# A change to a kernel

A Trainium2 kernel in raw Bass. Each change is traced through the code before it is run; then its result is given, and at the end why.

## The inputs

From the reference program:

~~~python
kernel_name = 'mk_adaln_ffn_d1_seqx_r4_6548fc'
_drawn_inputs = setup_inputs
def setup_inputs(seed: int=0):
    np.random.seed(seed)
    _w = jnp.asarray
    def _rec_inputs():
        import jax
        import jax.numpy as jnp
        _rk = jax.random.key(seed)
        x = -0.000125 + 0.9999 * jax.random.normal(jax.random.fold_in(_rk, 1), (2, 1024, 256), jnp.float32)
        _lenS = 1024 - jax.random.randint(jax.random.fold_in(_rk, 7), (2,), 0, max(1, 1024 // 4) + 1, jnp.int32)
        _lenS2 = 1024 - jax.random.randint(jax.random.fold_in(_rk, 8), (2,), 0, max(1, 1024 // 4) + 1, jnp.int32)
        cond_512 = 0.00782532 + 1.00527 * jax.random.normal(jax.random.fold_in(_rk, 11), (2, 128), jnp.float32)
        return (x, cond_512)
    x, cond_512 = _rec_inputs()
    def _L0_cond_setup():
        import jax, jax.numpy as jnp
        import numpy as np
        IN_DIM = 256
        OUT_DIM = 256
        MU_DIM = 128
        K = 30
        key = jax.random.key(seed)
        k1, k2, k3, k4, k5 = jax.random.split(key, 5)
        B, S = (16, 512)
        x = jax.random.normal(k1, (B, S, IN_DIM), dtype=jnp.float32)
        mu = jax.random.normal(k2, (B, MU_DIM), dtype=jnp.float32)
        W_dec = jax.random.normal(k3, (MU_DIM, (IN_DIM + 1) * K), dtype=jnp.float32) / np.sqrt(MU_DIM)
        b_dec = jax.random.normal(k4, ((IN_DIM + 1) * K,), dtype=jnp.float32) * 0.01
        V = jax.random.normal(k5, (K, OUT_DIM), dtype=jnp.float32) / np.sqrt(K)
        return {'x': x, 'mu': mu, 'W_dec': W_dec, 'b_dec': b_dec, 'V': V}
    _L0_cond_all = _L0_cond_setup()
    _L0_cond_in = {k: v for k, v in _L0_cond_all.items() if k in ('W_dec', 'b_dec', 'V')}
    del _L0_cond_all
    def _L0_ffn_setup():
        import jax, jax.numpy as jnp
        import numpy as np
        E = 8
        K = 2
        D = 256
        H = 256
        B, T = (2, 256)
        key = jax.random.key(seed)
        ks = jax.random.split(key, 6)
        s = 0.02
        return {'x': jax.random.normal(ks[0], (B, T, D), dtype=jnp.float32), 'gate_w': jax.random.normal(ks[1], (E, D), dtype=jnp.float32) * s, 'lb_bias': jnp.zeros((E,), dtype=jnp.float32), 'w1': jax.random.normal(ks[2], (E, H, D), dtype=jnp.float32) * s, 'w2': jax.random.normal(ks[3], (E, D, H), dtype=jnp.float32) * s, 'cfc': jax.random.normal(ks[4], (H, D), dtype=jnp.float32) * s, 'cproj': jax.random.normal(ks[5], (D, H), dtype=jnp.float32) * s}
    _L0_ffn_all = _L0_ffn_setup()
    _L0_ffn_in = {k: v for k, v in _L0_ffn_all.items() if k in ('gate_w', 'lb_bias', 'w1', 'w2', 'cfc', 'cproj')}
    del _L0_ffn_all
    return {'x': x, 'cond_512': cond_512, 'L0_cond_W_dec': _L0_cond_in['W_dec'], 'L0_cond_b_dec': _L0_cond_in['b_dec'], 'L0_cond_V': _L0_cond_in['V'], 'L0_ffn_gate_w': _L0_ffn_in['gate_w'], 'L0_ffn_lb_bias': _L0_ffn_in['lb_bias'], 'L0_ffn_w1': _L0_ffn_in['w1'], 'L0_ffn_w2': _L0_ffn_in['w2'], 'L0_ffn_cfc': _L0_ffn_in['cfc'], 'L0_ffn_cproj': _L0_ffn_in['cproj']}
def setup_inputs(seed=0):
    import zlib
    import numpy as np
    out = dict(_drawn_inputs(seed))
    spreads = {'L0_ffn_lb_bias': (0.0, 0.294)}
    factors = {'L0_cond_b_dec': 2.934}
    for name, (base, spread) in spreads.items():
        noise = np.random.default_rng([zlib.crc32(name.encode()), seed]).standard_normal(out[name].shape)
        drawn = base * np.exp(spread * noise) if base else spread * noise
        out[name] = jnp.asarray(drawn.astype(out[name].dtype))
    for name, factor in factors.items():
        out[name] = (out[name] * factor).astype(out[name].dtype)
    return out
~~~

## The kernel

This version passes the check below. Parts that the changes do not touch are left out, as marked.

~~~python
from contextlib import ExitStack
import concourse.bass as bass
from concourse import mybir
F32 = mybir.dt.float32
F32R = mybir.dt.float32r
F16 = mybir.dt.float16
I32 = mybir.dt.int32
ALU = mybir.AluOpType
ACT = mybir.ActivationFunctionType
X_AXIS = mybir.AxisListType.X
P = 128
BATCH, SEQ, D = 2, 1024, 256
N = BATCH * SEQ
E, H = 8, 256
MU, RANK = 128, 30
KD = D // P
CH = 512
NC = N // CH
CT = CH // P
G = 2
GN = N // G
GJ = GN // P
GC = NC // G
GT = (2 * GN + E * (P - 1)) // P
NT = G * GT
# ... lines 26 to 37 stand in the diff
    _at += _width
PACK = _at
F16_TRI, F16_ONES, F16_IOTA, F16_TILE, F16_PACK = 0, P, 2 * P, 3 * P, 3 * P + GT + GT % 2
def build_moe(nc, mu, small, small16, wdec, xT, xrows, experts, out):
    rows_dram = [nc.dram_tensor(f"cond_rows{g}", (GN, D), F32, kind="Internal").ap() for g in range(G)]
    y_dram = [nc.dram_tensor(f"expert_rows{g}", ((GT + 1) * P, D), F32, kind="Internal").ap() for g in range(G)]
    rows_v = [a.rearrange("(n t p) d -> n p t d", t=2, p=P) for a in rows_dram]
    y_v = [a.rearrange("(n t p) d -> n p t d", t=2, p=P) for a in y_dram]
    xrows_v = xrows.rearrange("(j p) d -> p j d", p=P)
    with ExitStack() as ctx:
        def sb(name, shape, dt=F32):
# ... lines 49 to 55 stand in the diff
        xo = sb("x_then_o", [P, NC, KD, CH])
        xo_hi = sb("xo_hi", [P, NC, KD, CH], F32R)
        xo_lo = sb("xo_lo", [P, NC, KD, CH], F32R)
# ... lines 59 to 71 stand in the diff
        lg = sb("logits", [P, G, GJ, E])
        biased = sb("biased", [P, 2, GJ, E])
        best = sb("best", [P, 2, GJ])
        score = sb("score", [P, GJ, E])
        top_score = sb("top_score", [P, GJ])
        sel = sb("sel", [P, G, 2, GJ, E])
        mask16 = sb("mask16", [P, G, GJ, E], F16)
# ... lines 79 to 95 left out
        gate_s = sb("gate_s", [P, G, GJ * E])
# ... lines 97 to 103 left out
        STAGE = (at + RING * 2 * D - N // P * D) // EW
        stage = [wreg[:, N // P * D + (STAGE - 1 - n) * EW:N // P * D + (STAGE - n) * EW] for n in range(STAGE)]
        fin_xo = xo[:, :, :, :].rearrange("p c k n -> p (c k n)")
        fin_at = N // P * D
        fin_fit = (RANK * (D + 1) - fin_at) // (2 * D)
        def fin(g, j, c):
            if g == 0:
# ... lines 111 to 117 stand in the diff
        ones = pack16[:, F16_ONES:F16_ONES + P]
        iota_lane = pack16[:, F16_IOTA:F16_IOTA + P]
        iota_tile = pack16[:, F16_TILE:F16_TILE + GT]
        ident = col("ident")
        bank = [ctx.enter_context(nc.psum_tensor(f"bank{i}", [P, 512], F32)) for i in range(8)]
        route_ps = bank[0:2]
        pair_ps = bank[2:4]
        cond_ps = bank[4:8]
        x_ps, z_ps, ht_ps, y_ps = bank[4:8]
        out_ps = bank[6:8]
# ... lines 128 to 138 stand in the diff
        fin_loaded = [sem(f"fin_loaded{j}") for j in range(GJ)]
        out_written = sem("out_written")
        decoded = sem("decoded")
        param_done = sem("param_done")
# ... lines 143 to 149 left out
        xt_done = sem("xt_done")
        z_done = sem("z_done")
        htr_done = sem("htr_done")
# ... lines 153 to 159 stand in the diff
        rows_copied = sem("rows_copied")
        relu_done = sem("relu_done")
        sh_hi = sem("sh_hi")
# ... lines 163 to 165 left out
        sigmoid_done = sem("sigmoid_done")
        x_lo = sem("x_lo")
        gate_lo = sem("gate_lo")
        ut_ready = sem("ut_ready")
        cw_lo = sem("cw_lo")
        bias_ready = sem("bias_ready")
# ... lines 172 to 174 left out
        lg_ready = sem("lg_ready")
# ... lines 176 to 178 left out
        squared = sem("squared")
        sh_lo = sem("sh_lo")
# ... lines 181 to 184 left out
        out_ready = sem("out_ready")
        x_lo_pool = sem("x_lo_pool")
        w_lo = sem("w_lo")
# ... lines 188 to 194 stand in the diff
        assert GT % 2 == 1 and 0 < LOOPS and NT % 2 == 0 and GJ * 2 * 256 == NC * KD * CH
        def for_pairs(engine, body):
            for q in range(HEAD):
                body(q, q % RING, q // RING)
            with engine.Fori(0, LOOPS) as i:
                for q0 in range(HEAD, HEAD + RING):
                    body(RING * i + q0, q0 % RING, i + q0 // RING)
# ... lines 202 to 209 left out
        def _(sp):
            sp.dma_start(mu_sb[:, :], mu).then_inc(mu_loaded, 16)
            for n in range(WG):
                g = WG - 1 - n
                lo, hi = g * WK * (D + 1), min((g + 1) * WK, RANK) * (D + 1)
                sp.dma_start(wreg[:, lo:hi], wdec[:, lo:hi]).then_inc(wdec_loaded[n], 16)
                if n == 3:
# ... lines 217 to 224 stand in the diff
                    first = (N // P * D + (STAGE - 1 - n) * EW) // (WK * (D + 1))
                    sp.wait_ge(decoded, WG - first)
                else:
                    sp.wait_ge(w_hi, n - STAGE + 1)
                    sp.wait_ge(w_lo, n - STAGE + 1)
                e = (n + E) % (E + 1)
                sp.dma_start(stage[n % STAGE], experts[e]).then_inc(stage_loaded[n % STAGE], 16)
                if n == STAGE:
                    sp.wait_ge(decoded, WG)
                    sp.dma_start(acc, xrows_v).then_inc(xrows_loaded, 16)
            def write_y(g, q, r, n, written=None):
                sp.wait_ge(y_copied, n)
# ... lines 237 to 247 left out
            sp.wait_ge(edge_written, 16)
            write_y(0, BOUNDARY, BOUNDARY % RING, BOUNDARY + 1)
            write_all(1, BOUNDARY + 1, NQ)
            for g in range(G):
                for j in range(GJ):
                    sp.wait_ge(out_ready, g * GJ + j + 1)
                    t0 = (g * GJ + j) * P
                    sp.dma_start(out[t0:t0 + P, :], fin(g, j, 1)).then_inc(out_written, 16)
            sp.wait_ge(out_written, 16 * G * GJ)
        @block.gpsimd
        def _(pool):
# ... lines 259 to 276 left out
            for q in range(NQ):
                for t in range(2):
                    s = 2 * q + t
                    g = s // GT
                    if s == 0:
# ... lines 282 to 289 stand in the diff
                        out=xs[:, q % RING, t, :], out_offset=None, in_=rows_dram[g],
                        in_offset=bass.IndirectOffsetOnAxis(ap=token_of[:, s:s + 1], axis=0),
                    ).then_inc(gathered[q % RING], 16)
                if q >= BOUNDARY + 6 and pending:
                    if pending[0] == (0, 0):
                        for r in range(RING):
                            pool.wait_ge(y_written[r], writes(r, BOUNDARY + 1))
                        pool.wait_ge(token_done, G)
                        pool.wait_ge(rows_done, G * GJ // 2)
                        pool.wait_ge(o_lo, NC)
# ... lines 300 to 309 left out
        def _(pe):
            mm = nc.tensor.matmul
            def split_product(dst, terms):
                last = None
                for n, ((s_hi, s_lo), (m_hi, m_lo)) in enumerate(terms):
                    mm(dst, s_hi, m_hi, start=(n == 0), stop=False)
                    mm(dst, s_hi, m_lo, start=False, stop=False)
                    last = mm(dst, s_lo, m_hi, start=False, stop=(n == len(terms) - 1))
                return last
            pe.wait_ge(mu_loaded, 16)
# ... lines 320 to 342 stand in the diff
                if c < DVE_X:
                    pe.wait_ge(x_lo, c + 1)
                else:
# ... lines 346 to 355 stand in the diff
                               cw_hl[:, b, 1, k * D + m * P:k * D + (m + 1) * P]),
                              (xo_hi[:, c, k, :], xo_lo[:, c, k, :])) for k in range(KD)]
                    split_product(cond_ps[n % 4][:, :], terms).then_inc(cond_done, 1)
            def logits(g):
                pe.wait_ge(gate_hi, 1)
                pe.wait_ge(gate_lo, 1)
                for j in range(GJ):
                    c, t = (g * GJ + j) // CT, (g * GJ + j) % CT
                    if t == 0:
                        pe.wait_ge(o_lo, c + 1)
                    n = 0
                    for k in range(KD):
                        for part in (xo_hi, xo_lo):
                            last = mm(route_ps[g][:, j * 2 * E:(j + 1) * 2 * E],
                                      part[:, c, k, t * P:(t + 1) * P],
                                      gate_hl[:, k, :, :].rearrange("p e s -> p (e s)"),
                                      start=(n == 0), stop=(n == 2 * KD - 1))
                            n += 1
                last.then_inc(logits_done, 1)
            def rows(g):
                for n in range(g * GJ // 2, (g + 1) * GJ // 2):
                    if n < 2:
# ... lines 378 to 383 stand in the diff
                            last = nc.tensor.transpose(pair_ps[n % 2][:, t * D + k * P:t * D + (k + 1) * P],
                                                       xo[:, c, k, tt * P:(tt + 1) * P], ident)
                    last.then_inc(rows_done, 1)
            def counts(g):
                pe.wait_ge(mask_ready, g + 1)
                cnt = route_ps[g][:, 0:GJ * E]
                flat = mask16[:, g, :, :].rearrange("p j e -> p (j e)")
                mm(cnt, tri, flat, start=True, stop=False)
                for j in range(GJ - 1):
                    later = GJ - 1 - j
                    mm(route_ps[g][:, (j + 1) * E:GJ * E].rearrange("p (j e) -> p j e", e=E), ones,
                       mask16[:, g, j:j + 1, :].to_broadcast([P, later, E]),
                       start=False, stop=(j == GJ - 2))
                mm(route_ps[g][:, GJ * E:(GJ + 1) * E], ones, msum16[:, g, :],
                   start=True, stop=True).then_inc(counts_done, 1)
            def tokens(g):
                for n in range(2 * GJ):
                    pe.wait_ge(onehot_ready, g * (2 * GJ + 1) + n + 2)
                    last = mm(route_ps[g][:, 0:GT], oh_lane[:, n, :], oh_token[:, n, :],
                              start=(n == 0), stop=(n == 2 * GJ - 1))
                last.then_inc(token_done, 1)
            def w_part(e, part, layer, k, m=None):
                lo = layer * KD * H + k * D
                return w_hl[:, e, part, lo:lo + D] if m is None else w_hl[:, e, part, lo + m * P:lo + (m + 1) * P]
            def shared_first(c):
                if c == 0:
                    pe.wait_ge(w_hi, 1)
                    pe.wait_ge(w_lo, 1)
# ... lines 412 to 420 stand in the diff
                    split_product(pair_ps[n % 2][:, :], terms).then_inc(sh1_done, 1)
            def shared_second(c):
                pe.wait_ge(sh_hi, KD * (c + 1))
                pe.wait_ge(sh_lo, KD * (c + 1))
                for v in range(2):
                    n = 2 * c + v
                    if n < 2:
                        pe.wait_ge(o_ready, KD * NC)
# ... lines 429 to 433 left out
                    for t in range(2):
                        at_ = (2 * v + t) * P
                        terms = [((sh_hl[:, 0, k, at_:at_ + P], sh_hl[:, 1, k, at_:at_ + P]),
                                  (w_part(E, 0, 1, k), w_part(E, 1, 1, k))) for k in range(KD)]
                        last = split_product(out_ps[n % 2][:, t * D:(t + 1) * D], terms)
                    last.then_inc(sh2_done, 1)
# ... lines 440 to 456 stand in the diff
                return w_hl[:, bass.ds(e, 1), part, lo:lo + D]
            def transpose_x(r, n_gathered):
                pe.wait_ge(gathered[r], 32 * n_gathered)
                for t in range(2):
                    for k in range(KD):
                        last = nc.tensor.transpose(x_ps[:, (t * KD + k) * P:(t * KD + k + 1) * P],
                                                   xs[:, r, t, k * P:(k + 1) * P], ident)
                last.then_inc(xt_done, 1)
            def first_layer(experts_, q):
                pe.wait_ge(xs_lo, q + 1)
                pe.wait_ge(squared, KD * GAP + q)
                for t in range(2):
                    terms = [((xs_hl[:, 0, t, k, :], xs_hl[:, 1, t, k, :]),
                              (dyn_w(experts_[t], 0, 0, k), dyn_w(experts_[t], 1, 0, k))) for k in range(KD)]
                    last = split_product(z_ps[:, t * H:(t + 1) * H], terms)
                last.then_inc(z_done, 1)
            def second_layer(experts_, q):
# ... lines 474 to 476 left out
                for t in range(2):
                    terms = [((ht_hl[:, 0, t, k, :], ht_hl[:, 1, t, k, :]),
                              (dyn_w(experts_[t], 0, 1, k), dyn_w(experts_[t], 1, 1, k))) for k in range(KD)]
                    last = split_product(y_ps[:, t * D:(t + 1) * D], terms)
                last.then_inc(yps_done, 1)
            def transpose_h(q):
                pe.wait_ge(squared, KD * GAP + q + 1)
                for t in range(2):
                    for k in range(KD):
                        last = nc.tensor.transpose(ht_ps[:, (t * KD + k) * P:(t * KD + k + 1) * P],
                                                   hid[:, t * H + k * P:t * H + (k + 1) * P], ident)
                last.then_inc(htr_done, 1)
            pe.wait_ge(w_lo, E + 1)
            pe.wait_ge(o_ready, KD * NC)
            pe.wait_ge(acc_ready, 2 * GAP)
# ... lines 492 to 497 left out
            def tile_pair(q, slot, turn, now, before):
                first_layer(now, q)
                if not is_last(q):
                    transpose_x((slot + 1) % RING, turn + (slot + 1) // RING + 1)
                if not is_first(q):
                    second_layer(before, q - 1)
                transpose_h(q)
            owner_regs = [pe.alloc_register(f"owner{n}") for n in range(2 * max(HEAD, RING + 1))]
# ... lines 506 to 512 stand in the diff
                for u in range(RING):
                    q0 = HEAD + u
                    tile_pair(RING * i + q0, q0 % RING, i + q0 // RING, experts_of[u + 1], experts_of[u])
            experts_of = load_experts(TAIL[0] - 1, len(TAIL) + 1)
            for u, q in enumerate(TAIL):
                tile_pair(q, q % RING, q // RING, experts_of[u + 1], experts_of[u])
# ... lines 519 to 523 left out
        def _(act):
            copy = nc.scalar.activation
            def split_x(c):
                act.wait_ge(x_loaded[c], 16)
                copy(xo_hi[:, c, :, :], xo[:, c, :, :], ACT.Copy).then_inc(x_hi, 1)
            def split_w(n):
                e = (n + E) % (E + 1)
                act.wait_ge(stage_loaded[n % STAGE], 16 * (n // STAGE + 1))
                copy(w_hl[:, e, 0, :], stage[n % STAGE], ACT.Copy).then_inc(w_hi, 1)
            def split_o(c):
                act.wait_ge(o_ready, KD * (c + 1))
                copy(xo_hi[:, c, :, :], xo[:, c, :, :], ACT.Copy).then_inc(o_hi, 1)
# ... lines 536 to 547 stand in the diff
                    act.wait_ge(squared, n_squared)
                copy(relu[:, :], ps[:, :], ACT.Relu).then_inc(relu_done, 1)
            def split_shared(c, m, n):
                act.wait_ge(squared, n + 1)
# ... lines 552 to 600 stand in the diff
                act.wait_ge(xt_done, q + 1)
                if not is_first(q):
                    act.wait_ge(z_done, q)
                copy(xs_hl[:, 0, :, :, :].rearrange("p t k n -> p (t k n)"), x_ps[:, :], ACT.Copy).then_inc(xs_hi, 1)
            def split_ht(q):
# ... lines 606 to 608 left out
                copy(ht_hl[:, 0, :, :, :].rearrange("p t k n -> p (t k n)"), ht_ps[:, :], ACT.Copy).then_inc(ht_hi, 1)
            def copy_y(q, slot, turn):
# ... lines 611 to 613 left out
                copy(y_sb[:, slot, :, :].rearrange("p t d -> p (t d)"), y_ps[:, :], ACT.Copy).then_inc(y_copied, 1)
            UNITS = KD * GAP
            def tile_pair(q, slot, turn):
                relu_unit(z_ps, z_done, q + 1, q + UNITS)
                if not is_last(q):
                    split_xs(q + 1)
                if not is_first(q):
                    copy_y(q - 1, (slot - 1) % RING, turn if slot else turn - 1)
                split_ht(q)
            split_xs(0)
            for_pairs(act, tile_pair)
            copy_y(LAST, LAST % RING, LAST // RING)
            for c in range(GAP, NC):
                for m in range(KD):
                    n = KD * c + m
                    relu_unit(pair_ps[n % 2], sh1_done, n + 1, n + NQ)
                    split_shared(c, m, n + NQ)
        @block.vector
        def _(dve):
            tt, ts, stt, red = (nc.vector.tensor_tensor, nc.vector.tensor_scalar,
                                nc.vector.scalar_tensor_tensor, nc.vector.tensor_reduce)
            steps = [0]
            def step(ins):
                ins.then_inc(route_step, 1)
                steps[0] += 1
                dve.wait_ge(route_step, steps[0])
            def split_x(c):
                dve.wait_ge(x_hi, c + 1)
                tt(xo_lo[:, c, :, :], xo[:, c, :, :], xo_hi[:, c, :, :].bitcast(F32), ALU.subtract).then_inc(x_lo, 1)
            def add_bias(c):
                b = c * CH // SEQ
                for m in range(KD):
                    dve.wait_ge(cond_done, KD * c + KD)
                    ts(xo[:, c, m, :], cond_ps[(KD * c + m) % 4][:, :], bias[:, m, b:b + 1], None,
                       ALU.add).then_inc(o_ready, 1)
# ... lines 649 to 673 stand in the diff
                        ALU.add).then_inc(mask_ready, 1)
            def place_experts(g):
                dve.wait_ge(counts_done, g + 1)
                step(ts(ntile_i[:, :], route_ps[g][:, GJ * E:(GJ + 1) * E], 1.0 / P,
                        (P - 1) / P - (P - 1) / (2 * P), ALU.mult, ALU.add))
                step(nc.vector.tensor_copy(scan[:, 0, 4:], ntile_i[:, :]))
                for n, d in enumerate((1, 2, 4)):
                    step(tt(scan[:, n + 1, 4:], scan[:, n, 4:], scan[:, n, 4 - d:4 + E - d], ALU.add))
                ends = scan[:, 3, 4:]
                step(tt(scan[:, 1, 4:], ends, scan[:, 0, 4:], ALU.subtract))
            def place_slots(g):
                step(stt(slot_e[:, :, :], scan[:, 1, 4:].unsqueeze(1).to_broadcast([P, GJ, E]), float(P),
                         route_ps[g][:, 0:GJ * E].rearrange("p (j e) -> p j e", e=E), ALU.mult, ALU.add))
                step(tt(picked[:, :, :, :].rearrange("p c j e -> p c (j e)"),
                        sel[:, g, :, :, :].rearrange("p c j e -> p c (j e)"),
                        slot_e[:, :, :].rearrange("p j e -> p (j e)").unsqueeze(1).to_broadcast([P, 2, GJ * E]),
                        ALU.mult))
                step(red(slot[:, :, :], picked[:, :, :, :], X_AXIS, ALU.add))
                step(ts(tile_i[:, :, :], slot[:, :, :], 1.0 / P, -(P - 1) / (2 * P), ALU.mult, ALU.add))
                step(nc.vector.tensor_copy(tile_f[:, :, :], tile_i[:, :, :]))
                step(stt(lane_f[:, :, :], tile_f[:, :, :], -float(P), slot[:, :, :], ALU.mult, ALU.add))
            def one_hot_tiles(g):
                if g:
                    dve.wait_ge(token_done, g)
                step(tt(oh_tile[:, :, :], iota_tile.unsqueeze(1).to_broadcast([P, 2 * GJ, GT]),
                        tile_f[:, :, :].rearrange("p c j -> p (c j)").unsqueeze(2).to_broadcast([P, 2 * GJ, GT]),
                        ALU.is_equal))
                token = col("token")
                tt(oh_token[:, :, :].rearrange("p (c j) n -> p c j n", c=2),
                   oh_tile[:, :, :].rearrange("p (c j) n -> p c j n", c=2),
                   token.unsqueeze(1).unsqueeze(3).to_broadcast([P, 2, GJ, GT]), ALU.mult).then_inc(onehot_ready, 1)
            def one_hot_lanes(first, end):
                for n in range(first, end):
                    ts(oh_lane[:, n, :], iota_lane, lane_f[:, n // GJ, n % GJ:n % GJ + 1], None,
                       ALU.is_equal).then_inc(onehot_ready, 1)
            def owners(g):
                step(tt(owner_cmp[:, :, :],
                        pack[0:1, COL["tile_no"][0]:COL["tile_no"][1]].unsqueeze(2).to_broadcast([1, GT, E]),
                        scan[0:1, 3, 4:].unsqueeze(1).to_broadcast([1, GT, E]), ALU.is_ge))
                step(red(owner_f[:, :], owner_cmp[:, :, :], X_AXIS, ALU.add))
                step(ts(owner[:, g * GT:(g + 1) * GT], owner_f[:, :], float(E - 1), None, ALU.min))
                step(ts(slot_i[:, g, :, :], slot[:, :, :], float(g * P), None, ALU.add))
            def token_ids(g):
                dve.wait_ge(token_done, g + 1)
                nc.vector.tensor_copy(token_of[:, g * GT:(g + 1) * GT], route_ps[g][:, 0:GT]).then_inc(token_ready, 1)
            def weights(g):
                dve.wait_ge(sigmoid_done, g + 1)
# ... lines 721 to 728 left out
            def square(ps, n, n_free, free):
# ... lines 730 to 732 left out
                stt(hid[:, :], ps[:, :], 0.0, relu[:, :], ALU.max, ALU.mult).then_inc(squared, 1)
            def shared_unit(c, m, n, n_free, free):
                square(pair_ps[(KD * c + m) % 2], n, n_free, free)
                dve.wait_ge(sh_hi, KD * c + m + 1)
                tt(sh_hl[:, 1, m, :], hid[:, :], sh_hl[:, 0, m, :].bitcast(F32), ALU.subtract).then_inc(sh_lo, 1)
            def add_shared(n):
                dve.wait_ge(xrows_loaded, 16)
                dve.wait_ge(sh2_done, n + 1)
                tt(acc[:, 2 * n:2 * n + 2, :], out_ps[n % 2][:, :].rearrange("p (t d) -> p t d", d=D),
# ... lines 742 to 807 stand in the diff
                tt(xs_hl[:, 1, :, :, :].rearrange("p t k n -> p (t k n)"), x_ps[:, :],
                   xs_hl[:, 0, :, :, :].rearrange("p t k n -> p (t k n)").bitcast(F32), ALU.subtract)\
                    .then_inc(xs_lo, 1)
            def split_ht(q):
                dve.wait_ge(ht_hi, q)
                tt(ht_hl[:, 1, :, :, :].rearrange("p t k n -> p (t k n)"), ht_ps[:, :],
# ... lines 814 to 829 left out
            def combine(g, j):
                dve.wait_ge(fin_loaded[j], 32 * (g + 1))
                stt(fin(g, j, 0), fin(g, j, 0), wgt[:, g, 0, j:j + 1], acc[:, g * GJ + j, :],
                    ALU.mult, ALU.add).then_inc(half_ready, 1)
                dve.wait_ge(half_ready, g * GJ + j + 1)
                stt(fin(g, j, 1), fin(g, j, 1), wgt[:, g, 1, j:j + 1], fin(g, j, 0),
                    ALU.mult, ALU.add).then_inc(out_ready, 1)
# ... lines 837 to 850 left out
def kernel(x, cond_512, L0_cond_W_dec, L0_cond_b_dec, L0_cond_V, L0_ffn_gate_w, L0_ffn_lb_bias,
           L0_ffn_w1, L0_ffn_w2, L0_ffn_cfc, L0_ffn_cproj):
    import numpy as np
    import concourse.bacc as bacc
    from concourse.bass_utils import run_bass_kernel_spmd
    def arr(a):
        return np.asarray(a)
    rows = arr(x).reshape(N, D)
# ... lines 859 to 873 stand in the diff
    put("ident", np.eye(P, dtype=np.float32))
    small16 = np.zeros((P, F16_PACK), np.float16)
    small16[:, F16_TRI:F16_TRI + P] = np.triu(np.ones((P, P), np.float16), 1)
    small16[:, F16_ONES:F16_ONES + P] = 1
    small16[:, F16_IOTA:F16_IOTA + P] = np.arange(P)
    small16[:, F16_TILE:F16_TILE + GT] = np.arange(GT)
# ... lines 880 to 893 left out
~~~

## The check

Each version is built for the chip and then run in the instruction-level simulator with its race detector on. The run must end, and the outputs must be finite and agree with the reference within bounds. A version can fail by a data race, a semaphore race, a deadlock, NaN or inf, wrong values, a read of memory that it has not written, or a refusal by the build. The simulator fills memory that was never written with NaN and refuses most reads of bytes that still belong to an earlier tile. The race detector takes semaphore waits and drains, with what follows from them, as order. Queue order serves between TensorE's matmuls and transposes, except in the row-tile case below; on another engine it does not order a compute instruction's write after an earlier compute instruction's read, whatever the distance. It also counts as data races, when nothing orders them, two engines on one PSUM bank and 32-partition quadrant, reads included; two matmuls from different row tiles of one tiling mode into one bank and quadrant; and two Pool instructions in which different Q7 cores both read or both write the same 16 partitions, the cores being counted from each operand's start partition. A wait on an engine's compute instruction covers its earlier compute instructions. Most reads of SBUF or PSUM bytes last written under another tensor's name are refused, padding included.

## Change 1, to the kernel above

~~~diff
--- before.py
+++ after.py
@@ -26,12 +26,14 @@
 NQ = NT // 2
 RING = 3
 LANE = 32
-WK = P // LANE
+WK = 4
 WG = -(-RANK // WK)
+MUZ = 2 * LANE - 1
+ORING = 4
 EW = KD * H + KD * D
 BIG = 3.0e38
 _WIDTHS = [("gate", KD * E), ("lb", E), ("rank_score", E), ("token", GJ), ("tile_no", GT),
-           ("b_dec", D + 1), ("ident", P), ("V", D)]
+           ("b_dec", D + 1), ("ident", P), ("V", BATCH * D)]
 COL, _at = {}, 0
 for _name, _width in _WIDTHS:
     COL[_name] = (_at, _at + _width)
@@ -49,7 +51,7 @@
             return ctx.enter_context(nc.sbuf_tensor(name, shape, dt))
         def sem(name):
             return ctx.enter_context(nc.semaphore(name))
-        mu_sb = sb("mu_sb", [P, LANE])
+        mu_sb = sb("mu_sb", [P, BATCH * MUZ])
         pack = sb("pack", [P, PACK])
         pack16 = sb("pack16", [P, F16_PACK], F16)
         wreg = sb("wdec_region", [P, RANK * (D + 1)])
@@ -59,13 +61,12 @@
         w_hl = sb("w_hl", [P, E + 1, 2, EW], F32R)
         cw_hl = sb("cw_hl", [P, BATCH, 2, KD * D], F32R)
         gate_hl = sb("gate_hl", [P, KD, E, 2], F32R)
-        ut_sb = sb("ut_sb", [RANK, BATCH, D + 1])
+        ut_sb = sb("ut_sb", [P, D + 1])
         bias = sb("bias", [P, KD, BATCH])
-        scratch = sb("scratch", [P, WG * (D + 1)])
-        u_rows = scratch[:, :].rearrange("p (g i) -> p g i", i=D + 1)
+        scratch = sb("scratch", [P, ORING * 2 * D])
+        orow = scratch[:, :].rearrange("p (s t d) -> p s t d", s=ORING, t=2)
         relu = scratch[:, 0:2 * H]
         hid = scratch[:, 2 * H:4 * H]
-        orow = scratch[:, 4 * H:4 * H + 4 * D].rearrange("p (s t d) -> p s t d", s=2, t=2)
         xs_hl = sb("xs_hl", [P, 2, 2, KD, P], F32R)
         ht_hl = sb("ht_hl", [P, 2, 2, KD, P], F32R)
         sh_hl = sb("sh_hl", [P, 2, KD, CH], F32R)
@@ -111,7 +112,7 @@
                 return fin_xo[:, (2 * j + c) * D:(2 * j + c + 1) * D]
             if j < fin_fit:
                 return wreg[:, fin_at + (2 * j + c) * D:fin_at + (2 * j + c + 1) * D]
-            return orow[:, j - fin_fit, c, :]
+            return orow[:, ORING - 2 + j - fin_fit, c, :]
         def col(name, rows=P):
             return pack[0:rows, COL[name][0]:COL[name][1]]
         tri = pack16[:, F16_TRI:F16_TRI + P]
@@ -128,11 +129,10 @@
         small_loaded = sem("small_loaded")
         mu_loaded = sem("mu_loaded")
         wdec_loaded = [sem(f"wdec_loaded{i}") for i in range(WG)]
-        ut_loaded = sem("ut_loaded")
         x_loaded = [sem(f"x_loaded{c}") for c in range(NC)]
         stage_loaded = [sem(f"stage_loaded{i}") for i in range(STAGE)]
         xrows_loaded = sem("xrows_loaded")
-        rows_written = [[sem(f"rows_written{g}{r}") for r in range(2)] for g in range(G)]
+        rows_written = [[sem(f"rows_written{g}{r}") for r in range(ORING)] for g in range(G)]
         gathered = [sem(f"gathered{r}") for r in range(RING)]
         y_written = [sem(f"y_written{r}") for r in range(RING)]
         edge_written = sem("edge_written")
@@ -153,7 +153,6 @@
         yps_done = sem("yps_done")
         x_hi = sem("x_hi")
         gate_hi = sem("gate_hi")
-        u_copied = sem("u_copied")
         cw_hi = sem("cw_hi")
         w_hi = sem("w_hi")
         o_hi = sem("o_hi")
@@ -188,7 +187,8 @@
         DVE_X = 3
         GAP = 2
         LAST = NQ - 1
-        HEAD = 2 + RING
+        COUNTS_AT, TOKENS_AT = 1, 6
+        HEAD = 2 + 2 * RING
         LOOPS = (NQ - HEAD - 1) // RING
         TAIL = range(HEAD + RING * LOOPS, NQ)
         BOUNDARY = (GT - 1) // 2
@@ -217,8 +217,6 @@
                     sp.dma_start(pack[:, :], small).then_inc(small_loaded, 16)
                     sp.dma_start(pack16[:, :], small16).then_inc(small_loaded, 16)
             for c in range(NC):
-                if c == 2:
-                    sp.wait_ge(u_copied, WG)
                 sp.dma_start(xo[:, c, :, :], xT[c]).then_inc(x_loaded[c], 16)
             for n in range(E + 1):
                 if n < STAGE:
@@ -282,8 +280,8 @@
                         pool.wait_ge(w_lo, E + 1)
                     if s % GT == 0:
                         pool.wait_ge(token_ready, g + 1)
-                        for r in range(2):
-                            pool.wait_ge(rows_written[g][r], 16 * (GJ // 4))
+                        for r in range(ORING):
+                            pool.wait_ge(rows_written[g][r], 16 * (GJ // (2 * ORING)))
                     if t == 0 and q >= RING:
                         pool.wait_ge(xt_done, q - RING + 1)
                     nc.gpsimd.indirect_dma_start(
@@ -320,23 +318,28 @@
             for n in range(WG):
                 pe.wait_ge(wdec_loaded[n], 16)
                 g = WG - 1 - n
-                for j in range(min(WK, RANK - g * WK)):
-                    k = g * WK + j
-                    last = mm(bank[g][j * LANE:(j + 1) * LANE, 0:D + 1], mu_sb[:, :],
-                              wreg[:, k * (D + 1):(k + 1) * (D + 1)], start=True, stop=True)
+                ranks = range(g * WK, min((g + 1) * WK, RANK))
+                for k in reversed(ranks):
+                    for b in range(BATCH):
+                        tile = k % 2 * BATCH + b
+                        at_ = b * MUZ + LANE - 1 - k
+                        last = mm(route_ps[0][tile * LANE:(tile + 1) * LANE, 0:D + 1], mu_sb[:, at_:at_ + LANE],
+                                  wreg[:, k * (D + 1):(k + 1) * (D + 1)],
+                                  start=(k >= RANK - 2), stop=(k < 2))
                 last.then_inc(decoded, 1)
             pe.wait_ge(small_loaded, 32)
             pe.wait_ge(ut_ready, 1)
+            v_of = [col("V")[:, b * D:(b + 1) * D] for b in range(BATCH)]
             for b in range(BATCH):
                 for h in range(KD):
-                    last = mm(pair_ps[b][:, h * D:(h + 1) * D], ut_sb[:, b, h * P:(h + 1) * P], col("V", RANK),
+                    last = mm(pair_ps[b][:, h * D:(h + 1) * D], ut_sb[:, h * P:(h + 1) * P], v_of[b],
                               start=True, stop=True)
                 last.then_inc(param_done, 1)
-                if b == 0:
-                    for m in range(KD):
-                        last = mm(cond_ps[0][:, m * BATCH:(m + 1) * BATCH],
-                                  col("V", RANK)[:, m * P:(m + 1) * P], ut_sb[:, :, D], start=True, stop=True)
-                    last.then_inc(param_done, 1)
+            for m in range(KD):
+                for b in range(BATCH):
+                    last = mm(cond_ps[3][:, m * BATCH + b:m * BATCH + b + 1], v_of[b][:, m * P:(m + 1) * P],
+                              ut_sb[:, D:D + 1], start=True, stop=True)
+            last.then_inc(param_done, 1)
             def cond(c):
                 b = c * CH // SEQ
                 pe.wait_ge(x_hi, c + 1)
@@ -346,10 +349,10 @@
                     pe.wait_ge(x_lo_pool, c + 1 - DVE_X)
                 pe.wait_ge(cw_hi, b + 1)
                 pe.wait_ge(cw_lo, b + 1)
-                if c == 0:
-                    pe.wait_ge(bias_ready, 1)
                 for m in range(KD):
                     n = KD * c + m
+                    if n == 3:
+                        pe.wait_ge(bias_ready, 1)
                     if n >= 4:
                         pe.wait_ge(o_ready, n - 3)
                     terms = [((cw_hl[:, b, 0, k * D + m * P:k * D + (m + 1) * P],
@@ -378,6 +381,8 @@
                         pe.wait_ge(cw_lo, n + 1)
                     else:
                         pe.wait_ge(rows_copied, n - 1)
+                    if n in (GJ // 2, GJ // 2 + 1):
+                        pe.wait_ge(squared, n - GJ // 2 + 1)
                     for t in range(2):
                         c, tt = (2 * n + t) // CT, (2 * n + t) % CT
                         for k in range(KD):
@@ -412,9 +417,9 @@
                 pe.wait_ge(o_lo, c + 1)
                 for m in range(KD):
                     n = KD * c + m
-                    if n < 2:
-                        pe.wait_ge(rows_copied, G * GJ // 2)
-                    else:
+                    if c < GAP:
+                        pe.wait_ge(rows_copied, (c + 1) * GJ // 2)
+                    if n >= 2:
                         pe.wait_ge(squared, (n - 1) if n < KD * GAP + 2 else (n - 1) + NQ)
                     terms = [((w_part(E, 0, 0, k, m), w_part(E, 1, 0, k, m)),
                               (xo_hi[:, c, k, :], xo_lo[:, c, k, :])) for k in range(KD)]
@@ -440,17 +445,16 @@
             for c in range(GC + 1):
                 cond(c)
             logits(0)
+            rows(0)
             for c in range(GC + 1, NC):
                 cond(c)
-            rows(0)
             counts(0)
-            logits(1)
-            rows(1)
             shared_first(0)
             tokens(0)
             shared_second(0)
+            logits(1)
+            rows(1)
             shared_first(1)
-            counts(1)
             shared_second(1)
             def dyn_w(e, part, layer, k):
                 lo = layer * KD * H + k * D
@@ -506,7 +510,9 @@
             experts_of = load_experts(0, HEAD)
             for q in range(HEAD):
                 tile_pair(q, q % RING, q // RING, experts_of[q], experts_of[q - 1])
-                if q == HEAD - 2:
+                if q == COUNTS_AT:
+                    counts(1)
+                if q == TOKENS_AT:
                     tokens(1)
             with pe.Fori(0, LOOPS) as i:
                 experts_of = load_experts(RING * i + (HEAD - 1), RING + 1)
@@ -536,12 +542,15 @@
             def copy_rows(n):
                 g = 2 * n // GJ
                 act.wait_ge(rows_done, n + 1)
-                if n >= 2:
-                    act.wait_ge(rows_written[2 * (n - 2) // GJ][n % 2], 16 * ((n - 2) % (GJ // 2) // 2 + 1))
-                copy(orow[:, n % 2, :, :], pair_ps[n % 2][:, :].rearrange("p (t d) -> p t d", d=D),
+                if n == GJ // 2:
+                    act.wait_ge(squared, KD)
+                    act.wait_ge(sh_lo, KD)
+                    act.wait_ge(sh_hi, KD)
+                copy(orow[:, n % ORING, :, :], pair_ps[n % 2][:, :].rearrange("p (t d) -> p t d", d=D),
                      ACT.Copy).then_inc(rows_copied, 1)
                 act.wait_ge(rows_copied, n + 1)
-                act.dma_start(rows_v[g][n % (GJ // 2)], orow[:, n % 2, :, :]).then_inc(rows_written[g][n % 2], 16)
+                act.dma_start(rows_v[g][n % (GJ // 2)], orow[:, n % ORING, :, :])\
+                    .then_inc(rows_written[g][n % ORING], 16)
             def relu_unit(ps, produced, n_produced, n_squared):
                 act.wait_ge(produced, n_produced)
                 if n_squared is not None:
@@ -552,49 +561,42 @@
                 if c >= 1:
                     act.wait_ge(sh2_done, 2 * c)
                 copy(sh_hl[:, 0, m, :], hid[:, :], ACT.Copy).then_inc(sh_hi, 1)
-            for n in range(WG):
-                g = WG - 1 - n
-                rows_ = min(WK, RANK - g * WK) * LANE
-                act.wait_ge(decoded, n + 1)
-                copy(u_rows[0:rows_, g, :], bank[g][0:rows_, 0:D + 1], ACT.Copy).then_inc(u_copied, 1)
-                act.wait_ge(u_copied, n + 1)
-                for b in range(BATCH):
-                    act.dma_start(ut_sb[g * WK:g * WK + rows_ // LANE, b, :],
-                                  u_rows[b:rows_:LANE, g, :]).then_inc(ut_loaded, 16)
             act.wait_ge(small_loaded, 32)
             copy(gate_hl[:, :, :, 0], col("gate").rearrange("p (k e) -> p k e", e=E), ACT.Copy).then_inc(gate_hi, 1)
-            for c in range(3):
+            for c in range(2):
                 split_x(c)
             for b in range(BATCH):
-                act.wait_ge(param_done, 2 * b + 1)
+                act.wait_ge(param_done, b + 1)
                 copy(cw_hl[:, b, 0, :], pair_ps[b][:, :], ACT.Copy).then_inc(cw_hi, 1)
-            for c in range(3, NC):
+            for c in range(2, NC):
                 split_x(c)
             split_w(0)
+            split_w(1)
             split_o(0)
-            split_w(1)
+            split_w(2)
             split_o(1)
-            split_w(2)
-            split_o(2)
             split_w(3)
-            split_o(3)
+            split_w(4)
             for n in range(GJ // 2):
                 copy_rows(n)
-            split_w(4)
-            for n in range(GJ // 2, GJ):
-                copy_rows(n)
+            split_o(2)
             split_w(5)
+            split_w(6)
             act.wait_ge(lg_ready, 1)
             copy(gate_s[:, 0, :], lg[:, 0, :, :].rearrange("p j e -> p (j e)"), ACT.Sigmoid).then_inc(sigmoid_done, 1)
-            w_n = 6
             for c in range(GAP):
                 for m in range(KD):
                     n = KD * c + m
+                    for r in range(ORING):
+                        act.wait_ge(rows_written[c][r], 16 * (GJ // (2 * ORING)))
                     relu_unit(pair_ps[n % 2], sh1_done, n + 1, n if n else None)
                     split_shared(c, m, n)
-                    if w_n <= E:
-                        split_w(w_n)
-                        w_n += 1
+                if c == 0:
+                    split_w(7)
+                    split_w(8)
+                    split_o(3)
+                    for n in range(GJ // 2, GJ):
+                        copy_rows(n)
             act.wait_ge(lg_ready, 2)
             copy(gate_s[:, 1, :], lg[:, 1, :, :].rearrange("p j e -> p (j e)"), ACT.Sigmoid).then_inc(sigmoid_done, 1)
             def split_xs(q):
@@ -649,25 +651,26 @@
             def split_o(c):
                 dve.wait_ge(o_hi, c + 1)
                 tt(xo_lo[:, c, :, :], xo[:, c, :, :], xo_hi[:, c, :, :].bitcast(F32), ALU.subtract).then_inc(o_lo, 1)
-            def choose(g):
+            def choose_one(g, c):
+                step(red(best[:, c, :], biased[:, c, :, :], X_AXIS, ALU.max))
+                step(tt(score[:, :, :], biased[:, c, :, :],
+                        best[:, c, :].unsqueeze(2).to_broadcast([P, GJ, E]), ALU.is_equal))
+                step(tt(score[:, :, :], score[:, :, :],
+                        col("rank_score").unsqueeze(1).to_broadcast([P, GJ, E]), ALU.mult))
+                step(red(top_score[:, :], score[:, :, :], X_AXIS, ALU.max))
+                step(tt(sel[:, g, c, :, :], score[:, :, :],
+                        top_score[:, :].unsqueeze(2).to_broadcast([P, GJ, E]), ALU.is_equal))
+            def choose_best(g):
                 dve.wait_ge(logits_done, g + 1)
                 red(lg[:, g, :, :], route_ps[g][:, 0:GJ * 2 * E].rearrange("p (j e s) -> p j e s", e=E, s=2),
                     X_AXIS, ALU.add).then_inc(lg_ready, 1)
                 dve.wait_ge(lg_ready, g + 1)
                 step(tt(biased[:, 0, :, :], lg[:, g, :, :],
                         col("lb").unsqueeze(1).to_broadcast([P, GJ, E]), ALU.add))
-                for c in range(2):
-                    step(red(best[:, c, :], biased[:, c, :, :], X_AXIS, ALU.max))
-                    step(tt(score[:, :, :], biased[:, c, :, :],
-                            best[:, c, :].unsqueeze(2).to_broadcast([P, GJ, E]), ALU.is_equal))
-                    step(tt(score[:, :, :], score[:, :, :],
-                            col("rank_score").unsqueeze(1).to_broadcast([P, GJ, E]), ALU.mult))
-                    step(red(top_score[:, :], score[:, :, :], X_AXIS, ALU.max))
-                    step(tt(sel[:, g, c, :, :], score[:, :, :],
-                            top_score[:, :].unsqueeze(2).to_broadcast([P, GJ, E]), ALU.is_equal))
-                    if c == 0:
-                        step(stt(biased[:, 1, :, :], sel[:, g, 0, :, :], -BIG, biased[:, 0, :, :],
-                                 ALU.mult, ALU.add))
+                choose_one(g, 0)
+            def choose_second(g):
+                step(stt(biased[:, 1, :, :], sel[:, g, 0, :, :], -BIG, biased[:, 0, :, :], ALU.mult, ALU.add))
+                choose_one(g, 1)
                 step(tt(mask16[:, g, :, :], sel[:, g, 0, :, :], sel[:, g, 1, :, :], ALU.add))
                 with nc.allow_low_precision(reason="sums of at most 8 ones are exact in float16"):
                     red(msum16[:, g, :], mask16[:, g, :, :].rearrange("p j e -> p e j"), X_AXIS,
@@ -742,66 +745,72 @@
                    acc[:, 2 * n:2 * n + 2, :], ALU.add).then_inc(acc_ready, 1)
             dve.wait_ge(small_loaded, 32)
             step(nc.vector.memset(scan[:, :, :], 0.0))
-            dve.wait_ge(ut_loaded, 16 * WG * BATCH)
-            tt(ut_sb[:, :, :], ut_sb[:, :, :], col("b_dec", RANK).unsqueeze(1).to_broadcast([RANK, BATCH, D + 1]),
-               ALU.add).then_inc(ut_ready, 1)
             dve.wait_ge(gate_hi, 1)
             tt(gate_hl[:, :, :, 1], col("gate").rearrange("p (k e) -> p k e", e=E),
                gate_hl[:, :, :, 0].bitcast(F32), ALU.subtract).then_inc(gate_lo, 1)
+            dve.wait_ge(decoded, WG)
+            tt(ut_sb[:, :], route_ps[0][:, 0:D + 1], col("b_dec"), ALU.add).then_inc(ut_ready, 1)
             for c in range(2):
                 split_x(c)
             for b in range(BATCH):
                 dve.wait_ge(cw_hi, b + 1)
                 tt(cw_hl[:, b, 1, :], pair_ps[b][:, :], cw_hl[:, b, 0, :].bitcast(F32), ALU.subtract)\
                     .then_inc(cw_lo, 1)
-                if b == 0:
-                    dve.wait_ge(param_done, 2)
-                    nc.vector.tensor_copy(bias[:, :, :],
-                                          cond_ps[0][:, 0:KD * BATCH].rearrange("p (m b) -> p m b", b=BATCH))\
-                        .then_inc(bias_ready, 1)
+            dve.wait_ge(param_done, BATCH + 1)
+            nc.vector.tensor_copy(bias[:, :, :], cond_ps[3][:, 0:KD * BATCH].rearrange("p (m b) -> p m b", b=BATCH))\
+                .then_inc(bias_ready, 1)
             for c in range(2, DVE_X):
                 split_x(c)
             dve.wait_ge(bias_ready, 1)
-            for c in range(GC + 1):
+            for c in range(GC):
                 add_bias(c)
                 split_o(c)
-            choose(0)
-            for c in range(GC + 1, NC):
-                add_bias(c)
-                split_o(c)
+            choose_best(0)
+            choose_second(0)
+            add_bias(GC)
+            split_o(GC)
             place_experts(0)
             place_slots(0)
             one_hot_tiles(0)
             one_hot_lanes(0, 2 * GJ)
+            token_ids(0)
             owners(0)
-            token_ids(0)
+            for c in range(GC + 1, NC):
+                add_bias(c)
+                split_o(c)
             UNITS = KD * GAP
-            for m in range(KD):
-                shared_unit(0, m, m, m, sh_lo if m else None)
-            choose(1)
-            for m in range(KD):
-                shared_unit(1, m, KD + m, KD + m, sh_lo)
+            for c in range(GAP):
+                for m in range(KD):
+                    n = KD * c + m
+                    shared_unit(c, m, n, n, sh_lo if n else None)
             for n in range(2 * GAP):
                 add_shared(n)
             def route_beside(q, place):
                 if place == 0:
                     if q == 0:
-                        place_experts(1)
+                        choose_best(1)
                     if q == 1:
-                        one_hot_tiles(1)
-                    if q in (2, 3):
-                        one_hot_lanes(4 * (2 * q - 3), 4 * (2 * q - 2))
-                    if q == 4:
                         weights(0)
+                    if q == 2:
+                        place_slots(1)
+                    if q in (3, 4, 5):
+                        one_hot_lanes(5 * (q - 3), 5 * (q - 3) + 2)
+                    if q == 6:
+                        owners(1)
+                    if q == 7:
+                        token_ids(1)
                 if place == 1:
                     if q == 0:
-                        place_slots(1)
-                    if q in (1, 2):
-                        one_hot_lanes(8 * (q - 1), 8 * (q - 1) + 4)
-                    if q == 3:
-                        owners(1)
-                    if q == 4:
-                        token_ids(1)
+                        choose_second(1)
+                    if q == 1:
+                        place_experts(1)
+                    if q == 2:
+                        one_hot_tiles(1)
+                    if q in (3, 4, 5):
+                        one_hot_lanes(5 * (q - 3) + 2, min(5 * (q - 3) + 5, 2 * GJ))
+                    if q == 6:
+                        one_hot_lanes(2 * GJ - 1, 2 * GJ)
+                    if q == 7:
                         weights(1)
             def split_xs(q):
                 dve.wait_ge(xs_hi, q)
@@ -859,15 +868,19 @@
     x_t = np.ascontiguousarray(rows.T.reshape(KD, P, NC, CH).transpose(2, 1, 0, 3))
     wdec = np.ascontiguousarray(arr(L0_cond_W_dec).reshape(MU, D + 1, RANK).transpose(0, 2, 1)).reshape(MU, -1)
     b_dec = arr(L0_cond_b_dec).reshape(D + 1, RANK)
-    mu = np.zeros((P, LANE), np.float32)
-    mu[:, 0:BATCH] = arr(cond_512).T
+    mu = np.zeros((P, BATCH, MUZ), np.float32)
+    mu[:, :, LANE - 1] = arr(cond_512).T
+    mu = mu.reshape(P, -1)
     small = np.zeros((P, PACK), np.float32)
     def put(name, a):
         small[0:a.shape[0], COL[name][0]:COL[name][1]] = a
-    put("b_dec", b_dec.T)
+    for k in range(RANK):
+        for b in range(BATCH):
+            row = (k % 2 * BATCH + b) * LANE + k
+            small[row, COL["b_dec"][0]:COL["b_dec"][1]] = b_dec[:, k]
+            small[row, COL["V"][0] + b * D:COL["V"][0] + (b + 1) * D] = arr(L0_cond_V)[k]
     put("gate", arr(L0_ffn_gate_w).T.reshape(KD, P, E).transpose(1, 0, 2).reshape(P, -1))
     put("lb", np.tile(arr(L0_ffn_lb_bias), (P, 1)))
-    put("V", arr(L0_cond_V))
     put("rank_score", np.tile(np.arange(E, 0, -1, dtype=np.float32), (P, 1)))
     put("token", (np.arange(GJ)[None, :] * P + np.arange(P)[:, None]).astype(np.float32))
     put("tile_no", np.tile(np.arange(GT, dtype=np.float32), (P, 1)))
~~~

### Trace

1. Hunks in order.
   - Constants: WK stays 4 (P // LANE = 4 before). MUZ = 63 and ORING = 4 are new, and V becomes 512 columns wide.
   - Buffers: mu_sb is [P, 126], ut_sb is [P, 257], and scratch shrinks from 2056 to 2048 floats. orow now covers all of scratch in 4 slots, with relu on slot 0 and hid on slot 1.
   - fin: the slot offset is ORING - 2.
   - Semaphores: ut_loaded and u_copied go, and rows_written has 4 per group.
   - HEAD = 8, plus COUNTS_AT and TOKENS_AT.
   - SP: the u_copied wait is dropped.
   - Pool: waits on four rows_written at 16 each.
   - PE: the decode accumulates into route_ps[0], the parameters use all 128 rows, the bias goes to cond_ps[3], new waits appear in rows and shared_first, and the sequence is reordered.
   - ACT: copy_rows gets new waits, the u copies go, and the sequence is reordered.
   - DVE: choose is split in two, the sequence is reordered, and route_beside is re-planned.
   - Host: mu, b_dec and V are laid out anew.

2. Constants by hand: NC = 4, GC = 2, GJ = 8, KD = 2, GAP = 2, GT = 3064 // 128 = 23, NT = 46, NQ = 23. LOOPS = (23 - 8 - 1) // 3 = 4, so TAIL = 20..22. The assert holds: GT is odd, LOOPS > 0, NT is even.

3. Decode. Does each rank land in its own row? For rank k the slice starts at b*63 + 31 - k and is 32 wide, so the mu column (31) is its column k. For k = 29, b = 1 it spans 65..97; for k = 0, b = 1 it spans 94..126, the end of the buffer. Tile = k % 2 * 2 + b picks a 32-partition quadrant. `start=(k >= RANK - 2)` is true for 29 and 28, the first visits to each parity. The Trainium skill's PSUM page gives the cleared region as bank times written quadrants, so the four groups in bank 0 do not clear one another. All use 128 rows, so no different row tiles meet. The sums are right.

4. Parameters. ut_sb is written by `tt(ut_sb[:, :], route_ps[0][:, 0:D + 1], col("b_dec"), ALU.add)` after `dve.wait_ge(decoded, WG)`, with one PSUM input. The host puts b_dec[:, k] and V[k] at row tile*32 + k, with zeros elsewhere, so v_of[b] selects batch b in a 128-row contraction. param_done reaches 1, 2, 3. ACT waits for b + 1 and DVE for 3. Every byte read has a writer.

5. Is the bias in cond_ps[3] overwritten too soon? Its first later writer is n = 3, and `if n == 3: pe.wait_ge(bias_ready, 1)` stands before it. Banks 4 to 6 no longer carry decode results, so n = 0..2 need no such wait. logits(0) rewrites route_ps[0] only after PE passed ut_ready.

6. Scratch aliasing. copy_rows(0..3) fills slots 0..3, and each DMA raises rows_written[0][r] to 16. Before the first relu, ACT waits `rows_written[c][r]` for all four r, so relu (slot 0) and then hid (slot 1) overwrite drained rows. copy_rows(4) waits for squared, sh_lo and sh_hi at 2, covering readers of relu and hid from chunk 0. Slots 2 and 3 were drained by the earlier waits. The aliasing is ordered.

7. Do the reordered queues still move? First the early part. PE does cond(0..2), logits(0), rows(0), cond(3). cond(3) is n = 6, 7 and needs o_ready 3 and 4, which DVE's add_bias(0) and add_bias(1) give. ACT does split_o(0) and split_o(1), then copies rows 0..3, then `split_o(2)`. DVE does chunks 0 and 1, choose_best(0), choose_second(0), then add_bias(2) and split_o(2). The last waits for o_hi 3, and ACT reaches that after copy_rows(3), which needs only rows_done from PE. The stage loads behind split_w depend partly on Pool's w_lo, whose lines are left out.

8. Middle part. PE counts(0) needs mask_ready 1, given by choose_second(0). shared_first(0) needs o_lo 1, the weights, and rows_copied 4; its n = 0, 1 do not wait for squared. tokens(0) needs onehot_ready 17, given by one_hot_tiles(0) and sixteen lanes. DVE's token_ids(0) then gets token_done 1, and owners(0) follows. No cycle to this point.

9. Next on DVE comes `for c in range(GC + 1, NC)`, which is c = 3 alone: add_bias(3), then split_o(3). add_bias(3) needs cond_done 8, which cond(3) supplies. split_o(3) opens with `dve.wait_ge(o_hi, c + 1)`, that is o_hi >= 4. Only after it does DVE reach `shared_unit(c, m, n, ...)`. Where is the fourth increment of o_hi on ACT?

10. The visible increment of o_hi is in ACT's split_o, called for 0, 1, 2 before the shared loop. The call for 3 stands under `if c == 0:`, after the whole `for m in range(KD)` loop of chunk 0. In that loop the first trip (m = 0, n = 0) runs relu_unit with sh1_done 1, which passes, then split_shared(0, 0, 0), which begins with `act.wait_ge(squared, n + 1)`, that is squared >= 1.

11. Who raises squared? The stt in DVE's square, reached from shared_unit and from the later tile pairs, all behind DVE's split_o(3) in program order. None ran earlier: shared_unit(0, 0) is the first call. So ACT holds at squared >= 1 with o_hi at 3, and DVE holds at o_hi >= 4 with squared at 0. Could queue lookahead help? The waits sit in each engine's own stream before the needed instruction, so neither is passed.

12. Did the version before avoid this? Its ACT called split_o(3) before copy_rows and the shared loop, and its DVE called split_o(3) before shared_unit. The reorder moved ACT's call behind the shared units but left DVE's ahead of them. An added increment of o_hi in unseen Pool lines would break the count for the old order as well: DVE's four splits matched ACT's four exactly.

13. Rest, briefly. PE's shared_second(0) waits for sh_hi 2, which never comes; logits(1) and the expert pairs hang behind it. SP waits for y_copied and Pool's group-1 part for token_ready. Later lanes cover 0..15: q = 3 gives 0..4, q = 4 gives 5..9, q = 5 gives 10..14, and q = 6 gives lane 15 in place 1. That plan is complete but is never reached.

14. Weighing: decode, parameter layout and scratch reuse close on their printed lines. The wait cycle between ACT's split_shared(0, 0, 0) and DVE's split_o(3) depends on no timing and is met on every schedule, before any output is written. The forecast is that the run stops with ACT, DVE and PE waiting on one another.

Verdict before the run: it deadlocks (chance of passing: 3 in 100).

### Result

The version deadlocked.

~~~text
DeadlockException: Deadlock detected!
simulate(): machine quiescent with 11 timeline(s) still parked — deadlock:
  Core 0: ACT waits for DVE, DVE waits for ACT.
  The program has branches, so an instruction said to be still to come may never run.
  Core 0: ACT is stuck at I-3084 (Activation, kernel.py:563): squared (Sem179) is 0 and must be >= 1. DVE I-3490 (TensorScalarPtr, kernel.py:736) would add 1, but comes 1 instruction after I-3488, where DVE is stuck; 21 more instructions would add to it.
  Core 0: DVE is stuck at I-3488 (TensorTensor, kernel.py:653): o_hi (Sem159) is 3 and must be >= 4. ACT I-3099 (Activation, kernel.py:541) would add 1, but comes 8 instructions after I-3084, where ACT is stuck.
  Core 0: SP is stuck at I-3871 (FusedRegOps, just before kernel.py:235): y_copied (Sem165) is 0 and must be >= 1. ACT I-3158 (Activation, kernel.py:616) would add 1, but comes 42 instructions after I-3084, where ACT is stuck; 13 more instructions would add to it.
  Core 0: PL is stuck at I-230 (TensorTensor, kernel.py:264): w_hi (Sem15
~~~

## Trying a fix

Steps 9 to 11 found this: ACT I-3084 needs squared >= 1, while DVE I-3488 needs o_hi >= 4, only 3. The repair puts ACT's `split_o(3)` before its shared units. The same slip likely hides at `act.wait_ge(lg_ready, 2)`: `choose_best(1)` moved into DVE's tile pair 0. The message is cut at PL.

~~~diff
--- before.py
+++ after.py
@@ -585,4 +585,5 @@
             act.wait_ge(lg_ready, 1)
             copy(gate_s[:, 0, :], lg[:, 0, :, :].rearrange("p j e -> p (j e)"), ACT.Sigmoid).then_inc(sigmoid_done, 1)
+            split_o(3)
             for c in range(GAP):
                 for m in range(KD):
@@ -595,9 +596,6 @@
                     split_w(7)
                     split_w(8)
-                    split_o(3)
                     for n in range(GJ // 2, GJ):
                         copy_rows(n)
-            act.wait_ge(lg_ready, 2)
-            copy(gate_s[:, 1, :], lg[:, 1, :, :].rearrange("p j e -> p (j e)"), ACT.Sigmoid).then_inc(sigmoid_done, 1)
             def split_xs(q):
                 act.wait_ge(xt_done, q + 1)
@@ -623,4 +621,7 @@
                     copy_y(q - 1, (slot - 1) % RING, turn if slot else turn - 1)
                 split_ht(q)
+                if is_first(q):
+                    act.wait_ge(lg_ready, 2)
+                    copy(gate_s[:, 1, :], lg[:, 1, :, :].rearrange("p j e -> p (j e)"), ACT.Sigmoid).then_inc(sigmoid_done, 1)
             split_xs(0)
             for_pairs(act, tile_pair)
~~~

ACT's `split_o(3)` now needs only o_ready 8. DVE's `add_bias(3)` gives it after token_done 1, and PE's `shared_first(0)` and `tokens(0)` need no squared. o_hi then reaches 4 before the first relu. The second sigmoid waits after ACT's share of tile pair 0, and its reader `weights(1)` stands at q == 7. The counts are unchanged. The left-out order of DVE's tile pair, where `place_experts(1)` waits for `counts(1)`, is the main risk. Chance of passing: 70 in 100.

The patched version passed the check.

The run confirms that the patch, as a whole, ends the deadlock; the patched version was not run on a chip. The `split_o(3)` lines in the first two hunks cure the reported cycle. ACT's first relu gives up running ahead of `add_bias(3)`. Moving DVE's `split_o(3)` between its chunk 0 and chunk 1 units would be another place to mend that cycle; this was not run. The moved `lg_ready` wait, a guess at DVE's left-out loop, was not tested alone.

## Why change 1 failed

Each engine runs its own stream in order, so a wait holds back every increment written after it. Before the change, `split_o(3)` stood ahead of the shared units on both engines.

A chip would hang on the same two waits. The Trainium skill's PSUM page calls the ScalarE and VectorE queues strict FIFO, and its hang page lists unsatisfiable semaphore waits as a cause of hangs. Not run on a chip.

The trace in hindsight. The forecast of a deadlock was right, and steps 9 to 11 decided it. The last sentence of step 14 counts PE among the engines that wait on one another; the message's cycle has ACT and DVE alone, and neither of their waits is on PE.

Step 13 is false in "Pool's group-1 part for token_ready": the message has PL stuck at I-230, a TensorTensor, on `w_hi`. ACT had made 7 `split_w` calls, 0 to 6. That Pool code is left out.

LOOPS = 4 in step 2 and the lanes 0 to 15 in step 13 recount correctly.

Step 7 left Pool's `w_lo` open; the result shows that ACT got past it to the shared loop and DVE to its `split_o(3)`. The trace never tested ACT's `act.wait_ge(lg_ready, 2)` before `split_xs(0)`, though `choose_best(1)` now sits in `route_beside`. The patched version moves that wait behind ACT's part of tile pair 0. A second cycle there is likely, but DVE's pair loop is left out and no run shows it.

To carry over. When a call is moved within one engine's in-order stream, list the waits it now stands behind, and check that no engine needs its increment before it can satisfy one of those waits.
